# A change to a kernel

A Trainium2 kernel in raw Bass. Each change is traced through the code before it is run; then its result is given, and at the end why.

## The inputs

From the reference program:

~~~python
kernel_name = 'mk_early_fusion_d1_tok_img1024_r4_38bcdd'
~~~

The reference program's inputs, by name, type and shape:

~~~text
x: float32 [64, 3, 84, 84]
txt: float32 [64, 77, 256]
L0_tok_W: float32 [768, 256]
L0_attn_Wq: float32 [256, 256]
L0_attn_Wk: float32 [256, 256]
L0_attn_Wv: float32 [256, 256]
L0_attn_gq: float32 [16]
L0_attn_gk: float32 [16]
L0_attn_Wo: float32 [256, 256]
L0_attn_bo: float32 [256]
L0_attn_ln_w: float32 [256]
L0_attn_ln_b: float32 [256]
L0_ffn_Wg: float32 [256, 8]
L0_ffn_W1: float32 [8, 256, 1024]
L0_ffn_b1: float32 [8, 1024]
L0_ffn_W2: float32 [8, 1024, 256]
L0_ffn_b2: float32 [8, 256]
~~~

## The kernel

This version passes the check below. Parts that the changes do not touch are left out, as marked.

~~~python
from contextlib import ExitStack
import numpy as np
import concourse.bass as bass
from concourse import mybir
F32 = mybir.dt.float32
BF16 = mybir.dt.bfloat16
I32 = mybir.dt.int32
U32 = mybir.dt.uint32
ALU = mybir.AluOpType
ACT = mybir.ActivationFunctionType
AX = mybir.AxisListType
P = 128
B, C_IN, IMG, PATCH = 64, 3, 84, 16
GRID = IMG // PATCH
N_PATCH = GRID * GRID
N_TXT = 77
N = N_PATCH + N_TXT
D = 256
KC = D // P
FLAT = C_IN * PATCH * PATCH
FLATC = FLAT // P
TOKENS = B * N
HEADS, HD = 16, 16
THRESH, SHARP = 0.29514, 15.0
LN_EPS, NORM_EPS = 1e-05, 1e-12
E, F = 8, 1024
FC = F // P
CAP = 2 * 2 * TOKENS // E
PAIR = 2
SLOTS = B // PAIR
GROUP = 4
GB = GROUP * PAIR
BIAS_PARTS = 3
HALF = HEADS // 2
QKV = 2 * D + D + 2 * HEADS
# ... lines 36 to 38 left out
TILE, PARTS = 256, 2
# ... lines 40 to 43 left out
ROWS = 2 * TOKENS
# ... lines 45 to 47 left out
NQK, NV2, NV1, NR2, NCOLS = 0, 2 * PAIR * HEADS, 2 * PAIR * HEADS + PAIR, 2 * PAIR * HEADS + 2 * PAIR, 2 * PAIR * HEADS + 3 * PAIR
class Steps:
    def __init__(self, eng, sem, per_round=0):
        self.eng, self.sem, self.n, self.base, self.per_round = eng, sem, 0, 0, per_round
    def mark(self, ins):
        self.n += 1
        return ins.then_inc(self.sem, 1)
    def settle(self):
        self.eng.wait_ge(self.sem, self.base + self.n)
    def do(self, ins):
        self.mark(ins)
        self.settle()
# ... lines 60 to 64 left out
    at = steps.n if steps else 0
# ... lines 66 to 78 left out
    for (sem, _), value in zip(waits, values):
# ... lines 80 to 89 left out
        yield steps.mark(nc.vector.scalar_tensor_tensor(out=t, in0=t, scalar=-0.5, in1=x, op0=ALU.mult, op1=ALU.mult))
        last = nc.vector.scalar_tensor_tensor(out=y, in0=t, scalar=1.5, in1=y, op0=ALU.add, op1=ALU.mult)
        yield steps.mark(last) if n < NEWTON_ROUNDS - 1 else last.then_inc(done, 1)
def prepare_and_tokenise(nc, m, dram):
    DEPTH, LOADS = 4, -(-B * N_PATCH // P)
    width = lambda c: min(P, B * N_PATCH - P * c)
    with ExitStack() as ctx:
        sb = lambda n, s, d: ctx.enter_context(nc.sbuf_tensor(n, s, d))
        sem = lambda n: ctx.enter_context(nc.semaphore(n))
# ... lines 99 to 112 left out
        bias = sb("bias", [P, E * D // P], F32)
# ... lines 114 to 120 left out
        ps_tok = [ctx.enter_context(nc.psum_tensor(f"ps_tok{i}", [P, 512], F32)) for i in range(2)]
        ps_bias = ctx.enter_context(nc.psum_tensor("ps_bias", [P, 512], F32))
# ... lines 123 to 141 left out
        def load(eng, c):
            cols = width(c)
            eng.dma_start(pat[:, c % DEPTH].rearrange("p f n -> p (f n)")[:, 0:FLATC * cols],
                          dram["patches"][:, FLATC * P * c:FLATC * P * c + FLATC * cols]).then_inc(pat_in[c % DEPTH], 16)
# ... lines 146 to 200 left out
        def _(pe):
            for c in range(LOADS):
# ... lines 203 to 213 left out
                if c == 6:
                    pe.wait_ge(ln_b_ready, 1)
                    for kc in range(KC):
                        mm = nc.tensor.matmul(ps_bias[:, :], ln_b_cols[:, kc, :], w_raw[:, kc, :], start=kc == 0, stop=kc == KC - 1)
                    mm.then_inc(bias_done, 1)
        @block.vector
        def _(dve):
# ... lines 221 to 223 left out
            def split_biases():
                dve.wait_ge(w_in, 16 * 10)
                dve.wait_ge(consts_in, 16 * 2)
                for i in range(3):
                    rest = bias if i == 0 else bias_rest
                    ins = nc.vector.tensor_copy(bias_parts[:, i], rest[:])
# ... lines 230 to 269 left out
            for half in range(2):
# ... lines 271 to 274 left out
                if half == 0:
                    dve.wait_ge(hi_ready, 1)
                    nc.vector.tensor_tensor(chunk(pat_lo, 0), chunk(pat, 0), chunk(pat_hi, 0), ALU.subtract).then_inc(lo_ready, 1)
            for c in range(1, LOADS):
# ... lines 279 to 281 left out
                nc.vector.tensor_tensor(chunk(pat_lo, c), chunk(pat, c), chunk(pat_hi, c), ALU.subtract).then_inc(lo_ready, 1)
# ... lines 283 to 295 left out
def plan_tiles(nc, m, st, small, large):
# ... lines 297 to 301 left out
    first, second, count, halves, full, begin, end, v_start, v_left, rest = [room(E) for _ in range(10)]
    whole_i = room(E).bitcast(I32)
    before = room(E * E).rearrange("p (a b) -> p a b", a=E)
# ... lines 305 to 322 left out
        st.do(v.scalar_tensor_tensor(out=v_start, in0=begin, scalar=float(-size), in1=v_start, op0=ALU.mult, op1=ALU.add))
        st.do(v.scalar_tensor_tensor(out=v_left, in0=begin, scalar=float(size), in1=v_left, op0=ALU.mult, op1=ALU.add))
# ... lines 325 to 343 left out
    st.do(v.tensor_tensor(full, end, begin, ALU.subtract))
    st.do(v.tensor_tensor(v_start, m.centre_e, first, ALU.subtract))
    st.do(v.tensor_copy(v_left, count))
    assign(slice(0, FULL), TILE)
    st.do(v.scalar_tensor_tensor(out=halves, in0=full, scalar=-2.0, in1=halves, op0=ALU.mult, op1=ALU.add))
    queue(halves)
    st.do(v.tensor_scalar(rest, full, float(TILE), None, ALU.mult))
    st.do(v.tensor_tensor(v_start, m.centre_e, first, ALU.subtract))
    st.do(v.tensor_tensor(v_start, v_start, rest, ALU.add))
    st.do(v.tensor_tensor(v_left, count, rest, ALU.subtract))
    assign(slice(FULL, TILES), P)
    st.do(v.tensor_tensor(start, start, rows, ALU.add))
    st.do(v.tensor_tensor(left, left, rows, ALU.subtract))
    for h in range(PARTS):
        st.do(v.tensor_tensor(m.valid[:, :, h], left, m.pos_p[:, h:h + 1].to_broadcast([P, TILES]), ALU.is_gt))
# ... lines 359 to 365 stand in the diff
    with ExitStack() as ctx:
# ... lines 367 to 373 stand in the diff
        inv = sb("inv", [P, 2, NCOLS], F32)
        inv_t = sb("inv_t", [P, NCOLS], F32)
# ... lines 376 to 387 stand in the diff
        gate_q = sb("gate_q", [P, PAIR, HEADS, HD], F32)
# ... lines 389 to 395 stand in the diff
        mask1 = sb("mask1", [P, GB, E], F32)
        mask2 = sb("mask2", [P, GB, E], F32)
        ex = sb("ex", [P, GB, E], F32)
        sg = sb("sg", [P, 2, GB, E], F32)
        top = sb("top", [P, GB, 8], F32)
        masks = sb("masks", [P, GB, 2, E], BF16)
# ... lines 402 to 407 left out
        bT, bQK0, bQK1, bV, bKT, bC = [pb(n) for n in ("bT", "bQK0", "bQK1", "bV", "bKT", "bC")]
        bS = ctx.enter_context(nc.psum_tensor("bS", [P, 2, 512], F32))
        bQK = [bQK0, bQK1]
        xT_ps = bT[:, 0:PAIR * KC * N].rearrange("p (b k n) -> p b k n", b=PAIR, k=KC)
        qkT_ps = bKT[:, 0:2 * KC * N].rearrange("p (c n) -> p c n", c=2 * KC)
        lg_ps = bT[:, 4 * N:4 * N + PAIR * E]
# ... lines 414 to 425 stand in the diff
            return lambda lag, count: 0 <= s - lag < count
        def run(eng, slot):
            for s in range(TOTAL):
                slot(s, s % RING, known(s))
        def tok_of(s):
            v = dram["tok"].rearrange("(g b n) d -> g n b d", b=PAIR, n=N_PATCH)
            return v[bass.ds(s, 1)].rearrange("o n b d -> (o n) b d")
        def txt_of(s):
            v = dram["txt"].rearrange("(g b) n d -> g n b d", b=PAIR)
            return v[bass.ds(s, 1)].rearrange("o n b d -> (o n) b d")
        def rows_of(t, s):
            v = t[0:TOKENS, :].rearrange("(g b n) d -> g n b d", b=PAIR, n=N)
# ... lines 438 to 447 stand in the diff
                    if late(s, 1):
# ... lines 449 to 464 stand in the diff
            def transposes(src, done):
                for b in range(PAIR):
# ... lines 467 to 476 stand in the diff
                for kc in range(KC):
                    mm = nc.tensor.matmul(out, lhsT[:, b, kc, :], w[:, kc, cols], start=first and kc == 0, stop=kc == KC - 1, skip_group_check=not first)
                return mm
            def ranks():
                mk = masks[0:N].rearrange("n b c e -> n (b c e)")
                add = lambda out, lhs, rhs, first, last: nc.tensor.matmul(out, lhs, rhs, start=first, stop=last, skip_group_check=True)
# ... lines 483 to 485 left out
                for b in range(GB):
                    mm = add(count_ps, m.ones[0:N, :], mk[:, b * W:(b + 1) * W], b == 0, b == GB - 1)
                mm.then_inc(q["pos_done"], GROUP)
            def slot(s, k, ok):
                p, a, o, r = s - PROJ, s - ATT, s - OUT, s - ROUTE
                has_p, has_a, has_o, has_r = ok(PROJ, SLOTS), ok(ATT, SLOTS), ok(OUT, SLOTS), ok(ROUTE, SLOTS)
                def turn(b):
                    n = 2 * a + b
                    pe.wait_ge(q["qn_ready"], n + 1)
                    if b == 0 and k == PLACE_AT and ok(PLACE, SLOTS):
                        pe.wait_ge(q["pos_read"], s - 1 - ROUTE)
                    if late(n, 1):
                        pe.wait_ge(q["qkT_ready"], n)
                    for c in range(2 * KC):
                        mm = nc.tensor.transpose(qkT_ps[:, c, :], qn[0:N, b, c * P:(c + 1) * P], m.ident_f[0:N, 0:N])
                    mm.then_inc(q["qkT_done"], 1)
                def scores(pair, b, half):
                    n = 2 * pair + b
                    pe.wait_ge(q["qkT_ready"], n + 1)
                    if late(n, 1) or half:
                        pe.wait_ge(q["sig_ready"], 2 * n + half)
                    for c in range(KC):
                        for odd in range(2):
                            for u in range(2):
                                first = 2 * HD * (2 * half + u)
# ... lines 511 to 517 stand in the diff
                        pe.wait_ge(q["gate_q_ready"], pair + 1)
                    if late(n, 1):
                        pe.wait_ge(q["c_ready"], n)
                    for kc in range(KC):
                        mm = nc.tensor.matmul(bC[:, (2 + kc) * N:(3 + kc) * N], gate_q[0:N, b].rearrange("n h d -> n (h d)")[:, kc * P:(kc + 1) * P],
                                              m.ident_f[0:N, 0:N], start=True, stop=True, skip_group_check=True)
                    if b == 0:
                        pe.wait_ge(q["vgate_ready"], pair + 1)
                    pe.wait_ge(q["sig_ready"], 2 * n + 2)
                    for c in range(KC):
                        for odd in range(2):
                            for j in range(4):
                                mm = nc.tensor.matmul(bC[32 * j:32 * j + 32, c * N:(c + 1) * N], v_pad[0:N, b, 4 * c + j, odd:odd + 2, :].rearrange("n x d -> n (x d)"),
                                                      sig[0:N, b, j // 2, j % 2, 2 * c + odd, :], start=odd == 0, stop=odd == 1, skip_group_check=True)
                    mm.then_inc(q["col_done"], 1)
                def project_qk(b):
                    if b == 0:
                        pe.wait_ge(q["x1T_hi"], p + 1)
                        pe.wait_ge(q["x1T_lo"], p + 1)
# ... lines 537 to 586 stand in the diff
                                     skip_group_check=True)
                    pe.wait_ge(q["c_ready"], 2 * o + 2)
                    for b in range(PAIR):
# ... lines 590 to 606 stand in the diff
                    ranks()
            run(pe, slot)
        @block.scalar
        def _(act):
            def slot(s, k, ok):
                p, a, o = s - PROJ, s - ATT, s - OUT
                has_p, has_a, has_o = ok(PROJ, SLOTS), ok(ATT, SLOTS), ok(OUT, SLOTS)
                def keep_turned(b):
# ... lines 615 to 621 stand in the diff
                    n = 2 * p + b
                    act.wait_ge(q["v_done"], n + 1)
                    if late(p, 1) and b == 0:
                        act.wait_ge(q["vgate_ready"], p)
# ... lines 626 to 632 stand in the diff
                                         bias=sig_bias[0:N, :], scale=SHARP).then_inc(q["sig_ready"], 1)
                def keep_gates(pair, b):
                    n = 2 * pair + b
                    act.wait_ge(q["col_done"], n + 1)
                    if late(n, 1):
                        act.wait_ge(q["c_ready"], n)
                    nc.scalar.copy(cg[:], bC[:, 2 * N:4 * N].rearrange("p (k n) -> p k n", n=N)).then_inc(q["cg_ready"], 1)
                def squares_of(b):
                    act.wait_ge(q["qk_done"], 2 * p + b + 1)
                    if b == 0:
# ... lines 643 to 654 stand in the diff
                    if late(r, 1):
# ... lines 656 to 688 stand in the diff
        def _(pool):
            nc.gpsimd.memset(sig_bias[:], -THRESH * SHARP).then_inc(q["bias_set"], 1)
            nc.gpsimd.memset(v_pad[:], 0.0).then_inc(q["pad_zero"], 1)
            pool.wait_ge(q["pad_zero"], 1)
            def scatter(c, k, ok, b):
                if ok(PLACE, SLOTS):
                    first = (k - PLACE) % RING
                    wait_before_dma(pool, (q["pad_zero"], 1), (q["entry_ready"], c + (GROUP - first)))
                    for i in range(2):
                        nc.gpsimd.indirect_dma_start(dram["table"], bass.IndirectOffsetOnAxis(ap=slot_i[0:N, PAIR * first + b, i:i + 1], axis=0),
                                                     entry[0:N, PAIR * first + b, i, :], None).then_inc(q["scattered"], 16)
            def slot(s, k, ok):
                p, a, o, c = s - PROJ, s - ATT, s - OUT, s - PLACE
                if k != PLACE_AT:
                    scatter(c, k, ok, 0)
                if ok(ATT, SLOTS):
                    pool.wait_ge(q["gate_ready"], a + 1)
                    if late(a, 1):
                        pool.wait_ge(q["col_done"], 2 * a)
                    for b in range(PAIR):
                        ins = nc.gpsimd.tensor_tensor(
                            v_pad[0:N, b, :, 0:3:2, :], vg[0:N, b, 0:D].rearrange("n (j u d) -> n j u d", u=2, d=HD),
                            gate[0:N, b, HEADS:].rearrange("n (j u) -> n j u", u=2).unsqueeze(3).to_broadcast([N, HALF, 2, HD]), ALU.mult)
                    ins.then_inc(q["vgate_ready"], 1)
# ... lines 713 to 717 left out
                if ok(0, SLOTS):
                    pool.wait_ge(q["w_hi_ready"], s + 1)
                    nc.gpsimd.tensor_tensor(m.w_ffn_lo[:, bass.ds(s, 1)].rearrange("p o c -> p (o c)"), w_stage[:],
                                            m.w_ffn_hi[:, bass.ds(s, 1)].rearrange("p o c -> p (o c)"), ALU.subtract).then_inc(q["w_lo_ready"], 1)
# ... lines 722 to 724 left out
        def _(dve):
# ... lines 726 to 739 left out
            def route():
# ... lines 741 to 746 left out
                yield v.tensor_tensor(X, L, wide(col(0)), ALU.subtract).then_inc(q["ex_ready"], GROUP)
            def read_ranks(done):
                dve.wait_ge(q["pos_done"], done)
                st.mark(v.tensor_copy(sums[:], count_ps))
                v.tensor_tensor(places[0:N].rearrange("n b c e -> n b (c e)"), rank_ps[0:N, :].rearrange("n (b w) -> n b w", w=W),
                                m.placed[0:N].unsqueeze(1).to_broadcast([N, GB, W]), ALU.add).then_inc(q["pos_read"], GROUP)
            def place(s):
# ... lines 754 to 760 left out
                yield st.mark(v.tensor_tensor(places[0:N], places[0:N], both(m.sign[0:N]), ALU.mult))
                st.mark(v.tensor_tensor(EX, EX, sg[0:N, 0], ALU.mult))
                yield st.mark(v.tensor_tensor(places[0:N], places[0:N], both(m.centre[0:N]), ALU.add))
                st.mark(v.tensor_reduce(col(2), EX, AX.X, ALU.add))
                yield st.mark(v.tensor_tensor(places[0:N], places[0:N], masks[0:N], ALU.mult))
                st.mark(v.tensor_tensor(EX, EX, M2, ALU.mult))
                if late(s, PLACE + GROUP):
                    dve.wait_ge(q["scattered"], 64 * (s - PLACE))
                yield st.mark(v.tensor_reduce(slot_f[0:N], places[0:N], AX.X, ALU.add))
                st.mark(v.tensor_reduce(col(3), EX, AX.X, ALU.add))
                st.mark(v.reciprocal(col(2), col(2)))
                yield st.mark(v.tensor_copy(slot_i[0:N], slot_f[0:N]))
                st.mark(v.tensor_scalar(col(6), col(2), 1e-9, None, ALU.add))
                st.mark(v.tensor_tensor(col(3), col(3), col(2), ALU.mult))
                yield st.mark(v.tensor_copy(entry[0:N, :, :, 0], m.token_id[0:N].unsqueeze(2).to_broadcast([N, GB, 2])))
                yield st.mark(v.tensor_tensor(col(6), col(6), col(3), ALU.add))
                st.mark(v.tensor_scalar(m.token_id[0:N], m.token_id[0:N], float(GB * N), None, ALU.add))
                yield st.mark(v.reciprocal(col(6), col(6)))
                yield v.tensor_tensor(entry[0:N, :, :, 1], top[0:N, :, 2:4], col(6).to_broadcast([N, GB, 2]), ALU.mult).then_inc(q["entry_ready"], GROUP)
# ... lines 780 to 787 stand in the diff
                    v.tensor_tensor(qn[0:N, b].rearrange("n (h d) -> n h d", d=HD), bQK[b][0:N, :].rearrange("n (h d) -> n h d", d=HD),
                                    now[:, NQK + b * 2 * HEADS:NQK + (b + 1) * 2 * HEADS].unsqueeze(2).to_broadcast([N, 2 * HEADS, HD]),
                                    ALU.mult).then_inc(q["qn_ready"], 1)
                def sum_squares(b):
                    dve.wait_ge(q["sq_ready"], 2 * p + b + 1)
                    at = NQK + b * 2 * HEADS
                    st.mark(v.tensor_reduce(squares[0:N, at:at + 2 * HEADS], qk_sq[0:N, b].rearrange("n (h d) -> n h d", d=HD), AX.X, ALU.add))
                def gate_collapse(pair, b):
                    n = 2 * pair + b
                    dve.wait_ge(q["cg_ready"], n + 1)
# ... lines 798 to 841 stand in the diff
                    chains.append(route())
                if k == PLACE_AT and ok(PLACE, SLOTS):
                    chains.append(place(s))
                st.settle()
                in_turn(st, *chains)
                if has_r:
                    if k == CHOOSE_AT and ok(PLACE - 1, SLOTS):
                        dve.wait_ge(q["ex_ready"], s - ROUTE)
# ... lines 850 to 900 stand in the diff
            dve.wait_ge(q["qkT_done"], 2 * SLOTS)
            st.settle()
            plan_tiles(nc, m, st, qn[:].rearrange("p b c -> p (b c)"), qk_sq[:].rearrange("p b c -> p (b c)"))
            st.settle()
def expert_tiles(nc, m, dram):
    UP, DOWN = 1, 2
    TOTAL = TILES + DOWN
    LOOP_FROM, UNROLL = 4, 2
    with ExitStack() as ctx:
        sb = lambda n, s, d: ctx.enter_context(nc.sbuf_tensor(n, s, d))
        sem = lambda n: ctx.enter_context(nc.semaphore(n))
        pb = lambda n: ctx.enter_context(nc.psum_tensor(n, [P, 512], F32))
# ... lines 913 to 920 left out
        xT = sb("xT", [P, 2, 2, KC, TILE], BF16)
# ... lines 922 to 931 left out
        q = {n: sem(n) for n in names}
# ... lines 933 to 935 left out
        late = lambda v, n: not isinstance(v, int) or v >= n
# ... lines 937 to 951 left out
        def _(sp):
            sp.wait_ge(q["b2_zero"], 1)
            sp.dma_start(b2_rows[0:BIAS_PARTS].rearrange("p e d -> p (e d)"), dram["bias_parts"]).then_inc(q["b2_in"], 16)
            def slot(s, k, ok):
                if ok(0, TILES):
# ... lines 957 to 960 left out
                    sp.dma_start(tab[:, k % 2, 0:n], dram["table"][bass.ds(start, P * n), :].rearrange("(h p) c -> p h c", p=P)).then_inc(tab_in[k % 2], 16)
# ... lines 962 to 964 left out
        def _(pool):
# ... lines 966 to 971 left out
            def slot(s, k, ok):
                d = s - DOWN
                if ok(0, TILES):
                    wait_before_dma(pool, (q["b2_in"], 16), (q["ids_ready"], s + 1), *([(q["turned"], s - 1)] if late(s, 2) else []))
# ... lines 976 to 983 left out
        def _(pe):
            pe.wait_ge(q["b2_in"], 16)
            def slot(s, k, ok):
# ... lines 987 to 989 left out
                if ok(UP, TILES):
# ... lines 991 to 994 left out
                    for c in range(KC):
                        for h in range(row_parts(u)):
                            mm = nc.tensor.transpose(x_ps[:, c, h * P:(h + 1) * P], x[:, (k - UP) % 2, h, c * P:(c + 1) * P], m.ident_f)
                    mm.then_inc(q["turned"], 1)
                if ok(DOWN, TILES):
                    at = k % 2
                    if late(d, 2):
                        pe.wait_ge(q["y_ready"], d - 1)
                    for h in range(row_parts(d)):
# ... lines 1004 to 1006 left out
                        for f in range(FC):
                            if h == 0 and f % 2 == 0:
                                pe.wait_ge(q["act_ready"], (FC // 2) * d + f // 2 + 1)
                            for a, w in ((act_hi, m.w_ffn_hi), (act_lo, m.w_ffn_hi), (act_hi, m.w_ffn_lo)):
                                rhs = w[:, bass.ds(2 * e_down + (2 * E + f // 4), 1), (f % 4) * D:(f % 4 + 1) * D].rearrange("p o d -> p (o d)")
                                mm = nc.tensor.matmul(out, a[:, at, f, rows], rhs, start=False, stop=f == FC - 1 and w is m.w_ffn_lo)
                    mm.then_inc(q["down_done"], 1)
                if ok(UP, TILES):
                    at = (k - UP) % 2
                    pe.wait_ge(q["xT_hi"], u + 1)
                    pe.wait_ge(q["xT_lo"], u + 1)
                    for b in range(FC // 2):
                        if late(u, 1):
                            pe.wait_ge(q["gelu_ready"], (FC // 2) * (u - 1) + b + 1)
                        for f in range(2):
                            parts = [(p, w, kc) for kc in range(KC) for p, w in ((0, m.w_ffn_hi), (1, m.w_ffn_hi), (0, m.w_ffn_lo))]
                            for i, (p, w, kc) in enumerate(parts):
                                lhs = w[:, bass.ds(2 * e_up + kc, 1), (2 * b + f) * P:(2 * b + f + 1) * P].rearrange("p o d -> p (o d)")
                                mm = nc.tensor.matmul(bH[b][:, f * TILE:f * TILE + P * row_parts(u)], lhs, xT[:, at, p, kc, 0:P * row_parts(u)],
# ... lines 1026 to 1029 left out
        def _(act):
            def slot(s, k, ok):
                u = s - UP
                if ok(UP, TILES):
                    at = (k - UP) % 2
# ... lines 1035 to 1038 left out
                    cols = slice(0, P * row_parts(u))
                    nc.scalar.copy(xT[:, at, 0, :, cols], x_ps[:, :, cols]).then_inc(q["xT_hi"], 1)
                    for b in range(FC // 2):
# ... lines 1042 to 1044 left out
                        for f in range(2):
                            ins = nc.scalar.activation(act_f[:, 2 * b + f, cols], bH[b][:, f * TILE:f * TILE + P * row_parts(u)], ACT.Gelu,
# ... lines 1047 to 1121 left out
        sb = lambda n, s, d: ctx.enter_context(nc.sbuf_tensor(n, s, d))
        self.w_ffn_hi = sb("w_ffn_hi", [P, WCHUNKS, WCH], BF16)
        self.w_ffn_lo = sb("w_ffn_lo", [P, WCHUNKS, WCH], BF16)
        self.w_hi = sb("w_hi", [P, KC, QKV], BF16)
        self.w_lo = sb("w_lo", [P, KC, QKV], BF16)
        self.w_out = sb("w_out", [P, KC, D], F32)
        self.w_gate = sb("w_gate", [P, KC, E], F32)
# ... lines 1129 to 1138 left out
        at = {}
# ... lines 1140 to 1146 left out
        self.below, self.tile_no, self.odd = at["below"], at["tile_no"], at["odd"]
def build(nc, dram):
    dram = dict(dram)
    dram["tok"] = nc.dram_tensor("tok_rows", [B * N_PATCH, D], F32, kind="Internal").ap()
    dram["bias_parts"] = nc.dram_tensor("bias_part_rows", [3, E * D], BF16, kind="Internal").ap()
    dram["xln"] = nc.dram_tensor("xln_rows", [TOKENS, D], F32, kind="Internal").ap()
    dram["table"] = nc.dram_tensor("table_rows", [E * ROWS, 2], F32, kind="Internal").ap()
# ... lines 1154 to 1188 left out
    dram = {k[3:]: nc.dram_tensor(k, v.shape, mybir.dt.from_np(v.dtype), kind="ExternalInput").ap() for k, v in arrays.items()}
# ... lines 1190 to 1193 left out
~~~

## The check

Each version is built for the chip and then run in the instruction-level simulator with its race detector on. The run must end, and the outputs must be finite and agree with the reference within bounds. A version can fail by a data race, a semaphore race, a deadlock, NaN or inf, wrong values, a read of memory that it has not written, or a refusal by the build. The simulator fills memory that was never written with NaN and refuses most reads of bytes that still belong to an earlier tile. The race detector takes semaphore waits and drains, with what follows from them, as order. Queue order serves between TensorE's matmuls and transposes, except in the row-tile case below; on another engine it does not order a compute instruction's write after an earlier compute instruction's read, whatever the distance. It also counts as data races, when nothing orders them, two engines on one PSUM bank and 32-partition quadrant, reads included; two matmuls from different row tiles of one tiling mode into one bank and quadrant; and two Pool instructions in which different Q7 cores both read or both write the same 16 partitions, the cores being counted from each operand's start partition. A wait on an engine's compute instruction covers its earlier compute instructions. Most reads of SBUF or PSUM bytes last written under another tensor's name are refused, padding included.

## Change 1, to the kernel above

~~~diff
--- before.py
+++ after.py
@@ -359,7 +359,7 @@
     st.do(v.tensor_copy(m.tile_info[:, 0, :], expert))
     st.do(v.tensor_copy(m.tile_info[:, 1, :], start))
 def fusion_attention(nc, m, dram):
-    PROJ, ATT, OUT, NORM, ROUTE, PLACE = 1, 2, 3, 4, 5, 10
+    PROJ, ATT, OUT, ROUTE, PLACE = 2, 3, 4, 5, 10
     TOTAL = SLOTS + PLACE
     RING = GROUP
     CHOOSE_AT, PLACE_AT = (PLACE - 1) % RING, PLACE % RING
@@ -367,7 +367,8 @@
         sb = lambda n, s, d: ctx.enter_context(nc.sbuf_tensor(n, s, d))
         sem = lambda n: ctx.enter_context(nc.semaphore(n))
         pb = lambda n: ctx.enter_context(nc.psum_tensor(n, [P, 512], F32))
-        h = sb("h", [P, RING, PAIR, D], F32)
+        h = sb("h", [P, 2, PAIR, D], F32)
+        h_again = sb("h_again", [P, 2, PAIR, D], F32)
         stats = sb("stats", [P, 2, PAIR, 6], F32)
         mv = sb("mv", [P, 2, PAIR, 2], F32)
         squares = sb("squares", [P, NCOLS], F32)
@@ -376,12 +377,13 @@
         x1 = sb("x1", [P, PAIR, D], F32)
         x2 = sb("x2", [P, PAIR, D], F32)
         qk_sq = sb("qk_sq", [P, PAIR, 2 * D], F32)
-        x1T = sb("x1T", [P, PAIR, 2, KC, N], BF16)
+        x1T = sb("x1T", [P, 2, PAIR, 2, KC, N], BF16)
         qn = sb("qn", [P, PAIR, 2 * D], F32)
         qkT = sb("qkT", [P, PAIR, 2 * KC, N], F32)
         odd_qT = sb("odd_qT", [P, PAIR, KC, N], F32)
         ln_scale = sb("ln_scale", [P, PAIR], F32)
-        ln_undo = sb("ln_undo", [P, 2, PAIR], F32)
+        ln_undo = sb("ln_undo", [P, RING, PAIR], F32)
+        x2_shift = sb("x2_shift", [P, PAIR], F32)
         sig = sb("sig", [P, PAIR, 2, 2, KC * 2, N], F32)
         vg = sb("vg", [P, PAIR, D + 2 * HEADS], F32)
         gate = sb("gate", [P, PAIR, 2 * HEADS], F32)
@@ -389,7 +391,7 @@
         v_pad = sb("v_pad", [P, PAIR, HALF, 3, HD], F32)
         cg = sb("cg", [P, KC, N], F32)
         cT = sb("cT", [P, PAIR, KC, N], F32)
-        h2 = sb("h2", [P, PAIR, D], F32)
+        h2 = sb("h2", [P, 2, PAIR, D], F32)
         x2T = sb("x2T", [P, PAIR, KC, N], F32)
         w_stage = sb("w_stage", [P, WCH], F32)
         logits = sb("logits", [P, GB, E], F32)
@@ -414,12 +416,14 @@
         W = 2 * E
         rank_ps, count_ps = bKT[:, 0:GB * W], bKT[:, GB * W:(GB + 1) * W]
         names = """x1_ready x1T_done x1T_hi x1T_lo qk_done v_done v_copied sq_ready inv_ready
-            qn_ready qkT_done qkT_ready score_done sig_ready gate_ready gate_q_ready vgate_ready
-            col_done cg_ready c_ready wo_done h2_ready out_stored x2_ready xln_stored x2T_done x2T_ready lg_done
+            qn_ready qkT_done qkT_ready score_done sig_ready gate_ready gate_q_ready x2_shift_ready vgate_ready
+            col_done cg_ready c_ready wo_done h2_ready x2_ready xln_stored x2T_done x2T_ready lg_done
             lg_read masks_ready pos_done pos_read entry_ready scattered w_loaded w_hi_ready w_lo_ready dve_steps2
             pad_zero bias_set ex_ready sg_ready""".split()
         q = {n: sem(n) for n in names}
-        h_loaded = [sem(f"h_loaded{i}") for i in range(RING)]
+        h_loaded = [sem(f"h_loaded{i}") for i in range(2)]
+        out_stored = [sem(f"out_stored{i}") for i in range(2)]
+        h_again_loaded = [sem(f"h_again_loaded{i}") for i in range(2)]
         block = ctx.enter_context(nc.Block())
         late = lambda x, n: x >= n
         def known(s):
@@ -438,10 +442,11 @@
             return v[bass.ds(s, 1)].rearrange("o n b d -> (o n) b d")
         @block.sync
         def _(sp):
-            def load_h(g, k):
-                sp.dma_start(h[0:N_PATCH, k], tok_of(g)).then_inc(h_loaded[k], 16)
-                sp.dma_start(h[N_PATCH:N, k], txt_of(g)).then_inc(h_loaded[k], 16)
-            load_h(0, 0)
+            def load(dst, g, loaded):
+                sp.dma_start(dst[0:N_PATCH, g % 2], tok_of(g)).then_inc(loaded[g % 2], 16)
+                sp.dma_start(dst[N_PATCH:N, g % 2], txt_of(g)).then_inc(loaded[g % 2], 16)
+            load(h, 0, h_loaded)
+            load(h, 1, h_loaded)
             def slot(s, k, ok):
                 o = s - OUT
                 if ok(0, SLOTS):
@@ -449,16 +454,20 @@
                         sp.wait_ge(q["w_hi_ready"], s)
                         sp.wait_ge(q["w_lo_ready"], s)
                     sp.dma_start(w_stage[:], dram["w_ffn"][bass.ds(s, 1)].rearrange("o p c -> p (o c)")).then_inc(q["w_loaded"], 16)
-                if ok(NORM, SLOTS):
-                    sp.wait_ge(q["x2_ready"], s - NORM + 1)
-                    sp.dma_start(rows_of(dram["xln"], s - NORM), x2[0:N]).then_inc(q["xln_stored"], 16)
                 if ok(OUT, SLOTS):
                     sp.wait_ge(q["h2_ready"], o + 1)
-                    sp.dma_start(rows_of(dram["out"], o), h2[0:N]).then_inc(q["out_stored"], 16)
-                if ok(-1, SLOTS):
-                    load_h(s + 1, (k + 1) % RING)
+                    sp.dma_start(rows_of(dram["out"], o), h2[0:N, o % 2]).then_inc(out_stored[o % 2], 16)
+                if ok(OUT - 2, SLOTS):
+                    load(h_again, o + 2, h_again_loaded)
+                if ok(-2, SLOTS):
+                    sp.wait_ge(q["x1_ready"], s + 1)
+                    load(h, s + 2, h_loaded)
+                if ok(OUT, SLOTS):
+                    sp.wait_ge(q["x2_ready"], o + 1)
+                    sp.dma_start(rows_of(dram["xln"], o), x2[0:N]).then_inc(q["xln_stored"], 16)
             run(sp, slot)
-            sp.wait_ge(q["out_stored"], 16 * SLOTS)
+            for i in range(2):
+                sp.wait_ge(out_stored[i], 16 * SLOTS // 2)
             sp.wait_ge(q["xln_stored"], 16 * SLOTS)
         @block.tensor
         def _(pe):
@@ -467,10 +476,10 @@
                     for kc in range(KC):
                         mm = nc.tensor.transpose(xT_ps[:, b, kc, :], src[0:N, b, kc * P:(kc + 1) * P], m.ident_f[0:N, 0:N])
                 mm.then_inc(done, 1)
-            def product(out, xT, b, hi, lo, cols, first=True):
+            def product(out, at, b, hi, lo, cols, first=True):
                 parts = [(x, w, kc) for kc in range(KC) for x, w in ((0, hi), (1, hi), (0, lo))]
                 for i, (x, w, kc) in enumerate(parts):
-                    mm = nc.tensor.matmul(out, xT[:, b, x, kc, :], w[:, kc, cols], start=first and i == 0, stop=i == len(parts) - 1,
+                    mm = nc.tensor.matmul(out, x1T[:, at, b, x, kc, :], w[:, kc, cols], start=first and i == 0, stop=i == len(parts) - 1,
                                           skip_group_check=not first)
                 return mm
             def exact(out, lhsT, b, w, cols, first=True):
@@ -511,7 +520,8 @@
                                 rows = slice(first, first + HD * (1 + odd))
                                 mm = nc.tensor.matmul(bS[0:N, u, (2 * c + odd) * N:(2 * c + odd + 1) * N], qkT[rows, b, KC + c, :],
                                                       (odd_qT if odd else qkT)[rows, b, c, :], start=True, stop=True)
-                    mm.then_inc(q["score_done"], 1)
+                                if c == KC - 1 and odd:
+                                    mm.then_inc(q["score_done"], 1)
                 def collapse(pair, b):
                     n = 2 * pair + b
                     if b == 0:
@@ -537,50 +547,24 @@
                     if late(p, 1):
                         pe.wait_ge(q["qn_ready"], 2 * p + b - 1)
                     nc.tensor.matmul(bQK[b][0:N, :], m.ones[:, 0:N], m.bias_rows[:, 0:GATE_AT], start=True, stop=False, skip_group_check=True)
-                    product(bQK[b][0:N, :], x1T, b, m.w_hi, m.w_lo, slice(0, 2 * D), first=False).then_inc(q["qk_done"], 1)
+                    product(bQK[b][0:N, :], p % 2, b, m.w_hi, m.w_lo, slice(0, 2 * D), first=False).then_inc(q["qk_done"], 1)
                 def project_v(b):
                     n = 2 * p + b
                     if late(n, 1):
                         pe.wait_ge(q["v_copied"], n)
-                    if b == 0 and ok(OUT + 1, SLOTS):
-                        pe.wait_ge(q["h2_ready"], o)
-                    product(bV[0:N, 0:D + 2 * HEADS], x1T, b, m.w_hi, m.w_lo, slice(2 * D, QKV))
+                    if b == 0 and has_o:
+                        pe.wait_ge(q["h2_ready"], o + 1)
+                    product(bV[0:N, 0:D + 2 * HEADS], p % 2, b, m.w_hi, m.w_lo, slice(2 * D, QKV))
                     nc.tensor.matmul(bV[0:N, D:D + 2 * HEADS], m.ones[:, 0:N], m.bias_rows[:, GATE_AT:OUT_AT], start=False, stop=True,
                                      skip_group_check=True).then_inc(q["v_done"], 1)
                 if has_a:
                     turn(0)
                 if has_p:
                     project_qk(0)
-                if has_o:
-                    scores(o, 1, 1)
-                if has_p:
-                    project_qk(1)
-                if has_r:
-                    pe.wait_ge(q["x2_ready"], r + 1)
-                    if has_p:
-                        pe.wait_ge(q["x1T_lo"], p + 1)
-                        pe.wait_ge(q["x1T_hi"], p + 1)
-                    elif ok(ROUTE + 1, SLOTS):
-                        pe.wait_ge(q["lg_read"], r)
-                    transposes(x2, q["x2T_done"])
-                if has_a:
-                    turn(1)
+                if has_a:
                     scores(a, 0, 0)
                 if has_o:
-                    collapse(o, 1)
-                if has_r:
-                    pe.wait_ge(q["x2T_ready"], r + 1)
-                    for b in range(PAIR):
-                        mm = exact(lg_ps[0:N, b * E:(b + 1) * E], x2T, b, m.w_gate, slice(0, E))
-                    mm.then_inc(q["lg_done"], 1)
-                if has_p:
-                    project_v(0)
-                if has_a:
-                    scores(a, 0, 1)
-                if has_p:
-                    project_v(1)
-                if has_o:
-                    pe.wait_ge(q["v_copied"], 2 * p + 2 if has_p else 2 * SLOTS)
+                    pe.wait_ge(q["v_copied"], 2 * min(p, SLOTS))
                     if late(o, 1) and not has_p:
                         pe.wait_ge(q["h2_ready"], o)
                     nc.tensor.matmul(bV[0:N, :], m.ones[:, 0:N], m.bias_rows[:, OUT_AT:BIASES].unsqueeze(1).to_broadcast([P, PAIR, D]), start=True, stop=False,
@@ -590,17 +574,40 @@
                         mm = exact(bV[0:N, b * D:(b + 1) * D], cT, b, m.w_out, slice(0, D), first=False)
                     mm.then_inc(q["wo_done"], 1)
                 if has_a:
+                    scores(a, 0, 1)
+                if has_p:
+                    project_qk(1)
+                if has_a:
+                    turn(1)
+                    collapse(a, 0)
                     scores(a, 1, 0)
+                if has_r:
+                    pe.wait_ge(q["x2_ready"], r + 1)
+                    if late(s, 1):
+                        pe.wait_ge(q["x1T_lo"], min(s, SLOTS))
+                    if late(r, 1):
+                        pe.wait_ge(q["lg_read"], r)
+                    transposes(x2, q["x2T_done"])
+                if has_p:
+                    project_v(0)
+                if has_a:
+                    scores(a, 1, 1)
+                if has_r:
+                    pe.wait_ge(q["x2T_ready"], r + 1)
+                    for b in range(PAIR):
+                        mm = exact(lg_ps[0:N, b * E:(b + 1) * E], x2T, b, m.w_gate, slice(0, E))
+                    mm.then_inc(q["lg_done"], 1)
+                if has_p:
+                    project_v(1)
+                if has_a:
+                    collapse(a, 1)
                 if ok(0, SLOTS):
                     pe.wait_ge(q["x1_ready"], s + 1)
                     if has_r:
                         pe.wait_ge(q["lg_read"], r + 1)
                     elif late(s, 1):
                         pe.wait_ge(q["x1T_lo"], s)
-                        pe.wait_ge(q["x1T_hi"], s)
                     transposes(x1, q["x1T_done"])
-                if has_a:
-                    collapse(a, 0)
                 if k == CHOOSE_AT and ok(PLACE - 1, SLOTS):
                     pe.wait_ge(q["masks_ready"], s - ROUTE)
                     pe.wait_ge(q["qkT_ready"], 2 * a + 2 if has_a else 2 * SLOTS)
@@ -615,7 +622,7 @@
                     n = 2 * a + b
                     act.wait_ge(q["qkT_done"], n + 1)
                     if late(n, 2):
-                        act.wait_ge(q["score_done"], 2 * n - 2)
+                        act.wait_ge(q["score_done"], 4 * n - 4)
                     nc.scalar.copy(qkT[:, b], qkT_ps)
                     nc.scalar.activation(odd_qT[:, b], qkT_ps[:, 0:KC], ACT.Copy, scale=m.odd).then_inc(q["qkT_ready"], 1)
                 def keep_v(b):
@@ -626,7 +633,8 @@
                     nc.scalar.copy(vg[0:N, b], bV[0:N, 0:D + 2 * HEADS]).then_inc(q["v_copied"], 1)
                 def resonance(pair, b, half):
                     n = 2 * pair + b
-                    act.wait_ge(q["score_done"], 2 * n + half + 1)
+                    for u in range(2):
+                        act.wait_ge(q["score_done"], 4 * n + 2 * half + u + 1)
                     if late(n, 2) and half == 0:
                         act.wait_ge(q["col_done"], n - 1)
                     nc.scalar.activation(sig[0:N, b, half].rearrange("n u j t -> n u (j t)"), bS[0:N, :, 0:4 * N], ACT.Sigmoid,
@@ -643,12 +651,29 @@
                         if late(p, 1):
                             act.wait_ge(q["inv_ready"], s)
                     nc.scalar.activation(qk_sq[0:N, b], bQK[b][0:N, :], ACT.Square).then_inc(q["sq_ready"], 1)
+                def keep_x2(b):
+                    if b == 0:
+                        act.wait_ge(q["x2_shift_ready"], o + 1)
+                        if late(o, 1):
+                            act.wait_ge(q["xln_stored"], 16 * o)
+                            act.wait_ge(q["x2T_done"], o)
+                    ins = nc.scalar.activation(x2[0:N, b], h2[0:N, o % 2, b], ACT.Identity, bias=x2_shift[0:N, b:b + 1],
+                                               scale=inv[0:N, k % 2, NV2 + b:NV2 + b + 1])
+                    if b == PAIR - 1:
+                        ins.then_inc(q["x2_ready"], 1)
                 if has_a:
                     keep_turned(0)
                 if has_p:
                     squares_of(0)
-                if has_o:
-                    resonance(o, 1, 1)
+                if has_a:
+                    resonance(a, 0, 0)
+                    resonance(a, 0, 1)
+                if has_p:
+                    squares_of(1)
+                if has_a:
+                    keep_turned(1)
+                    keep_gates(a, 0)
+                    resonance(a, 1, 0)
                 if ok(ROUTE, SLOTS):
                     r = s - ROUTE
                     act.wait_ge(q["x2T_done"], r + 1)
@@ -656,33 +681,28 @@
                         act.wait_ge(q["lg_done"], r)
                     nc.scalar.copy(x2T[:], xT_ps).then_inc(q["x2T_ready"], 1)
                 if has_p:
-                    squares_of(1)
-                if has_a:
-                    keep_turned(1)
-                    resonance(a, 0, 0)
-                if has_o:
-                    keep_gates(o, 1)
-                if has_p:
                     keep_v(0)
                 if has_a:
-                    resonance(a, 0, 1)
+                    resonance(a, 1, 1)
                 if has_p:
                     keep_v(1)
                 if ok(0, SLOTS):
                     act.wait_ge(q["w_loaded"], 16 * (s + 1))
                     nc.scalar.copy(m.w_ffn_hi[:, bass.ds(s, 1)].rearrange("p o c -> p (o c)"), w_stage[:]).then_inc(q["w_hi_ready"], 1)
+                if has_o:
+                    keep_x2(0)
+                    keep_x2(1)
+                if has_a:
+                    keep_gates(a, 1)
+                if ok(0, SLOTS):
                     act.wait_ge(q["x1T_done"], s + 1)
-                    if late(s, 1):
-                        act.wait_ge(q["v_done"], 2 * s)
-                    nc.scalar.copy(x1T[:, :, 0], xT_ps).then_inc(q["x1T_hi"], 1)
-                if has_a:
-                    keep_gates(a, 0)
+                    if late(s, 2):
+                        act.wait_ge(q["v_done"], 2 * s - 2)
+                    nc.scalar.copy(x1T[:, s % 2, :, 0], xT_ps).then_inc(q["x1T_hi"], 1)
                 if k == CHOOSE_AT and ok(PLACE - 1, SLOTS):
                     act.wait_ge(q["ex_ready"], s - ROUTE)
                     nc.scalar.activation(sg[0:N, 0], ex[0:N], ACT.Sigmoid)
                     nc.scalar.activation(sg[0:N, 1], ex[0:N], ACT.Sigmoid, scale=-1.0).then_inc(q["sg_ready"], GROUP)
-                if has_a:
-                    resonance(a, 1, 0)
             act.wait_ge(q["bias_set"], 1)
             run(act, slot)
         @block.gpsimd
@@ -780,8 +800,7 @@
             def slot(s, k, ok):
                 p, a, o, r = s - PROJ, s - ATT, s - OUT, s - ROUTE
                 has_p, has_a, has_o, has_r = ok(PROJ, SLOTS), ok(ATT, SLOTS), ok(OUT, SLOTS), ok(ROUTE, SLOTS)
-                t, has_n = s - NORM, ok(NORM, SLOTS)
-                now, was, undo = inv[0:N, k % 2], inv[0:N, (k + 1) % 2], ln_undo[0:N, k % 2]
+                now, was = inv[0:N, k % 2], inv[0:N, (k + 1) % 2]
                 def normalise(b):
                     if late(p, 1):
                         dve.wait_ge(q["qkT_done"], 2 * p + b - 1)
@@ -798,44 +817,59 @@
                     if b == 0 and late(pair, 1):
                         dve.wait_ge(q["wo_done"], pair)
                     v.tensor_tensor(cT[:, b], bC[:, 0:2 * N].rearrange("p (k n) -> p k n", n=N), cg[:], ALU.mult).then_inc(q["c_ready"], 1)
+                if ok(1, SLOTS):
+                    dve.wait_ge(q["x1T_hi"], s)
+                    v.tensor_tensor(x1T[:, (s - 1) % 2, :, 1], xT_ps, x1T[:, (s - 1) % 2, :, 0], ALU.subtract).then_inc(q["x1T_lo"], 1)
+                if has_o:
+                    gate_collapse(o, 1)
                 if has_a:
                     dve.wait_ge(q["v_copied"], 2 * a + 2)
                     st.mark(v.tensor_tensor(gate[0:N], vg[0:N, :, D:], was[:, NQK:NV2].rearrange("n (b h) -> n b h", b=PAIR), ALU.mult))
                 if ok(0, SLOTS):
-                    dve.wait_ge(h_loaded[k], (s - k) * (32 // RING) + 32)
+                    dve.wait_ge(h_loaded[s % 2], 32 * (s // 2 + 1))
                     for b in range(PAIR):
-                        st.mark(v.bn_stats(stats[0:N, 0, b], h[0:N, k, b]))
+                        st.mark(v.bn_stats(stats[0:N, 0, b], h[0:N, s % 2, b]))
+                if has_a:
                     st.settle()
+                    v.tensor_copy(gate_q[0:N], gate[0:N, :, 0:HEADS].unsqueeze(3).to_broadcast([N, PAIR, HEADS, HD])).then_inc(q["gate_q_ready"], 1)
+                    v.tensor_tensor(gate[0:N, :, HEADS:], gate[0:N, :, HEADS:], ln_undo[0:N, a % RING].unsqueeze(2).to_broadcast([N, PAIR, HEADS]),
+                                    ALU.mult).then_inc(q["gate_ready"], 1)
+                if has_o:
+                    dve.wait_ge(q["wo_done"], o + 1)
+                    dve.wait_ge(h_again_loaded[o % 2], 32 * (o // 2 + 1))
+                    if late(o, 2):
+                        dve.wait_ge(q["x2_ready"], o - 1)
+                        dve.wait_ge(out_stored[o % 2], 16 * (o // 2))
+                    v.tensor_tensor(h2[0:N, o % 2], bV[0:N, :].rearrange("n (b d) -> n b d", b=PAIR), h_again[0:N, o % 2],
+                                    ALU.add).then_inc(q["h2_ready"], 1)
+                    dve.wait_ge(q["h2_ready"], o + 1)
+                    for b in range(PAIR):
+                        st.mark(v.bn_stats(stats[0:N, 1, b], h2[0:N, o % 2, b]))
                 if has_p:
                     sum_squares(0)
+                st.settle()
                 if ok(0, SLOTS):
                     for b in range(PAIR):
                         st.mark(v.bn_aggr(mv[0:N, 0, b], stats[0:N, 0, b]))
+                if has_o:
+                    for b in range(PAIR):
+                        st.mark(v.bn_aggr(mv[0:N, 1, b], stats[0:N, 1, b]))
+                st.settle()
+                if ok(0, SLOTS):
+                    st.mark(v.tensor_scalar(squares[0:N, NV1:NR2], mv[0:N, 0, :, 1], LN_EPS, None, ALU.add))
+                if has_o:
+                    st.mark(v.tensor_scalar(squares[0:N, NV2:NV1], mv[0:N, 1, :, 1], LN_EPS, None, ALU.add))
                 if ok(0, SLOTS):
                     st.settle()
-                    st.mark(v.tensor_scalar(squares[0:N, NV1:NR2], mv[0:N, 0, :, 1], LN_EPS, None, ALU.add))
+                    st.do(v.reciprocal(squares[0:N, NR2:NCOLS], squares[0:N, NV1:NR2]))
+                    st.do(v.tensor_tensor(squares[0:N, NR2:NCOLS], squares[0:N, NR2:NCOLS], mv[0:N, 0, :, 1], ALU.mult))
+                    st.mark(v.tensor_scalar(squares[0:N, NR2:NCOLS], squares[0:N, NR2:NCOLS], LN_EPS, None, ALU.add))
                 if has_p:
                     sum_squares(1)
-                if ok(0, SLOTS):
-                    st.settle()
-                    st.mark(v.reciprocal(squares[0:N, NR2:NCOLS], squares[0:N, NV1:NR2]))
-                if has_a:
-                    st.settle()
-                    v.tensor_tensor(gate[0:N, :, HEADS:], gate[0:N, :, HEADS:], undo.unsqueeze(2).to_broadcast([N, PAIR, HEADS]),
-                                    ALU.mult).then_inc(q["gate_ready"], 1)
-                if ok(0, SLOTS):
-                    st.settle()
-                    st.mark(v.tensor_tensor(squares[0:N, NR2:NCOLS], squares[0:N, NR2:NCOLS], mv[0:N, 0, :, 1], ALU.mult))
-                if has_o:
-                    gate_collapse(o, 1)
-                if has_p:
                     st.settle()
                     st.mark(v.tensor_scalar(squares[0:N, NQK:NV2], squares[0:N, NQK:NV2], NORM_EPS * NORM_EPS, None, ALU.max))
-                if ok(0, SLOTS):
-                    st.settle()
-                    st.mark(v.tensor_scalar(squares[0:N, NR2:NCOLS], squares[0:N, NR2:NCOLS], LN_EPS, None, ALU.add))
                 chains = []
-                if ok(0, SLOTS) or has_p or has_n:
+                if ok(0, SLOTS) or has_p or has_o:
                     chains.append(inverse_sqrt(nc, st, q["inv_ready"], now, squares[0:N], inv_t[0:N]))
                 if k == CHOOSE_AT and ok(PLACE - 1, SLOTS):
                     dve.wait_ge(q["lg_read"], s - ROUTE)
@@ -850,51 +884,29 @@
                     dve.wait_ge(q["lg_done"], r + 1)
                     at = slice(PAIR * ((k - ROUTE) % RING), PAIR * ((k - ROUTE) % RING + 1))
                     v.tensor_copy(logits[0:N, at], lg_ps[0:N, :].rearrange("n (b e) -> n b e", e=E)).then_inc(q["lg_read"], 1)
-                if ok(0, SLOTS) or has_p or has_n:
+                if ok(0, SLOTS) or has_p or has_o:
                     dve.wait_ge(q["inv_ready"], s + 1)
+                if has_o:
+                    if late(o, 1):
+                        dve.wait_ge(q["x2_ready"], o)
+                    v.scalar_tensor_tensor(out=x2_shift[0:N], in0=mv[0:N, 1, :, 0], scalar=-1.0, in1=now[:, NV2:NV1],
+                                           op0=ALU.mult, op1=ALU.mult).then_inc(q["x2_shift_ready"], 1)
                 if ok(0, SLOTS):
+                    st.mark(v.tensor_tensor(ln_undo[0:N, s % RING], now[:, NR2:NCOLS], squares[0:N, NR2:NCOLS], ALU.mult))
                     st.mark(v.tensor_tensor(ln_scale[0:N], now[:, NV1:NR2], now[:, NR2:NCOLS], ALU.mult))
-                    st.do(v.tensor_tensor(undo, now[:, NR2:NCOLS], squares[0:N, NR2:NCOLS], ALU.mult))
+                if has_p:
+                    normalise(0)
+                if has_a:
+                    gate_collapse(a, 0)
+                if has_p:
+                    normalise(1)
+                if ok(0, SLOTS):
+                    st.settle()
                     if late(s, 1):
                         dve.wait_ge(q["x1T_done"], s)
                     for b in range(PAIR):
-                        ins = v.tensor_scalar(x1[0:N, b], h[0:N, k, b], mv[0:N, 0, b, 0:1], ln_scale[0:N, b:b + 1], ALU.subtract, ALU.mult)
+                        ins = v.tensor_scalar(x1[0:N, b], h[0:N, s % 2, b], mv[0:N, 0, b, 0:1], ln_scale[0:N, b:b + 1], ALU.subtract, ALU.mult)
                     ins.then_inc(q["x1_ready"], 1)
-                if has_n:
-                    if late(t, 1):
-                        dve.wait_ge(q["xln_stored"], 16 * t)
-                        dve.wait_ge(q["x2T_done"], t)
-                    for b in range(PAIR):
-                        ins = v.tensor_scalar(x2[0:N, b], h2[0:N, b], mv[0:N, 1, b, 0:1], now[:, NV2 + b:NV2 + b + 1], ALU.subtract, ALU.mult)
-                    ins.then_inc(q["x2_ready"], 1)
-                if has_p:
-                    normalise(0)
-                    normalise(1)
-                if has_a:
-                    dve.wait_ge(q["gate_ready"], a + 1)
-                    v.tensor_copy(gate_q[0:N], gate[0:N, :, 0:HEADS].unsqueeze(3).to_broadcast([N, PAIR, HEADS, HD])).then_inc(q["gate_q_ready"], 1)
-                if has_o:
-                    dve.wait_ge(q["wo_done"], o + 1)
-                    if late(o, 1):
-                        dve.wait_ge(q["x2_ready"], o)
-                        dve.wait_ge(q["out_stored"], 16 * o)
-                    v.tensor_tensor(h2[0:N], bV[0:N, :].rearrange("n (b d) -> n b d", b=PAIR), h[0:N, (k - OUT) % RING],
-                                    ALU.add).then_inc(q["h2_ready"], 1)
-                    dve.wait_ge(q["h2_ready"], o + 1)
-                    for b in range(PAIR):
-                        st.mark(v.bn_stats(stats[0:N, 1, b], h2[0:N, b]))
-                    st.settle()
-                if ok(0, SLOTS):
-                    dve.wait_ge(q["x1T_hi"], s + 1)
-                    v.tensor_tensor(x1T[:, :, 1], xT_ps, x1T[:, :, 0], ALU.subtract).then_inc(q["x1T_lo"], 1)
-                if has_o:
-                    for b in range(PAIR):
-                        st.mark(v.bn_aggr(mv[0:N, 1, b], stats[0:N, 1, b]))
-                if has_a:
-                    gate_collapse(a, 0)
-                if has_o:
-                    st.settle()
-                    st.mark(v.tensor_scalar(squares[0:N, NV2:NV1], mv[0:N, 1, :, 1], LN_EPS, None, ALU.add))
                 if k == CHOOSE_AT and ok(PLACE - 1, SLOTS):
                     read_ranks(s - ROUTE)
             run(dve, slot)
~~~

### Trace

**Step 1, the hunks.**
1. The stage lags become PROJ=2, ATT=3, OUT=4. NORM goes; ROUTE=5 and PLACE=10 stay.
2. `h` shrinks to 2 buffers. `h_again` (2), a second x1T buffer, `ln_undo` with RING entries, `x2_shift` and a second `h2` buffer are new.
3. `x2_shift_ready` is new. `out_stored`, `h_loaded` and `h_again_loaded` become lists of two.
4. SP: two preloads, `load(h_again, o+2)`, `load(h, s+2)` after x1_ready, and the xln store moves to the OUT stage.
5. PE: the body is reordered, and score_done rises twice per `scores`.
6. ACT: the body is reordered, `keep_x2` is new, and the x1T parity and waits change.
7. DVE: the body is reordered; x1T_lo moves to the next slot, h2 moves early, x2_shift replaces the x2 block.

N=102 and SLOTS=32. In slot s: p=s-2, a=s-3, o=s-4, r=s-5.

**Step 2, score_done.** `if c == KC - 1 and odd: mm.then_inc` fires for u=0 and u=1, so 2 per half and 4 per n. `resonance` waits for 4n+2half+1 and then +2. For n=0, half=1 these are 3 and 4. `keep_turned` waits for 4n-4, which is everything through n-2, the last user of `qkT[:, b]`. Could the two increments swap, since u=0 and u=1 are different row tiles? The TensorE page of the Trainium skill states that matmuls start and complete in program order, and the second wait takes both counts anyway. The tiles write different banks (`bS[0:N, u, ...]`). Half 1 writes those banks from rows 64 and 96 only after `sig_ready` 2n+half. Closed.

**Step 3, bT.** Slot s, PE: the x2 transposes wait for x2_ready r+1, `x1T_lo` min(s,32) and lg_read r. The gate matmuls wait for x2T_ready. The x1 transposes wait for `lg_read` r+1, or x1T_lo s when r is absent. The DVE read of `xT_ps` for x1T_lo now happens at the top of slot s+1. Is it overtaken? At s=6 the x2 transposes wait for x1T_lo 6, the count reached by the read for s=5. At s=4 no r exists and the x1 transposes wait for x1T_lo 4. ACT's read comes before DVE's through `x1T_hi`, so dropping the separate hi wait loses nothing.

**Step 4, x1T parity.** ACT writes `x1T[:, s % 2, :, 0]` after v_done 2s-2, which covers pair s-2, the buffer's last reader. DVE writes the low half of (s-1)%2 after x1T_hi s. PE reads p%2 after x1T_hi and x1T_lo p+1 = s-1, both reached by slot s-1. In slot 2 pair 0 needs count 1, made in slot 1. Every byte read is written first.

**Step 5, bV.** The output projection waits for v_copied 2·min(p,32); at s=35 that is 64. The next `project_v(0)` waits for h2_ready o+1, DVE's read. Without p, `h2_ready` o guards the bank. `project_v(1)` waits for v_copied 2p+1. No engine pair is left open.

**Step 6, bQK, bKT, bC.** `project_qk(b)` waits for qn_ready 2p+b-1. `turn` waits for qkT_ready n. `collapse` waits for c_ready n, and `keep_gates` for col_done n+1 and c_ready n. `gate_collapse(o,1)` in slot s supplies c_ready 2a, needed by `collapse(a,0)`; `gate_collapse(a,0)` supplies 2a+1 for `collapse(a,1)`. Ranks wait for qkT_ready, and the next turn(0) for pos_read. The counts agree.

**Step 7, deadlock, middle slot s=10 (p=8, a=7, o=6, r=5).**
- DVE: x1T_hi 10 and cg_ready 14 come from slot 9. h2 needs wo_done 7. PE reaches it after turn(0), project_qk(0) and scores(7,0,0), and needs c_ready 14, just made.
- DVE sum_squares(0) needs squares_of(0), which needs only project_qk(0). sum_squares(1) needs ACT past resonance(7,0,1), which follows the output projection on PE. That projection needs nothing later from DVE.
- PE collapse(7,0) needs gate_q_ready 8 and vgate_ready 8, both led by DVE instructions before h2.
- lg_done 6 needs the x2T copy, which needs the x2 transposes (x2_ready 6 from slot 9), after scores(7,1,0). project_v(0) needs h2_ready 7, already made.
- DVE then issues x2_shift, normalise(0) and gate_collapse(7,0). ACT's keep_x2 and keep_gates(7,1), and PE's collapse(7,1), follow. x1 is next; the x1 transposes feed ACT's last copy.
- SP waits for h2_ready, x1_ready and x2_ready in the order they appear. w_loaded is issued first in its slot.

No cycle appears. At the end, s=35, gate_collapse(31,1) takes cg_ready 64 from slot 34.

**Step 8, loads and stores.** h_loaded[s%2] needs 32·(s//2+1), from two DMAs of 16. The next load to that buffer follows x1_ready s+1, after both DVE reads, so no foreign increment can meet the wait. h_again for pair g is issued in slot g+2 and read in slot g+4; the refill follows h2_ready of the same parity. Partitions 0:25 and 25:102 together cover 0:N. h2[o%2] is rewritten after x2_ready o-1 and `out_stored[o % 2]` 16·(o//2), where one store is in flight at a time. The final waits are 256 each, for 16 stores each.

**Step 9, x2.** `x2_shift` = -mean·inv, and Identity gives inv·h2 + shift, the old value. Bias and scale are [N,1] SBUF operands, legal for ACT. `x2_shift_ready` covers DVE's earlier h2 and inv writes. x2 is overwritten after xln_stored 16·o and x2T_done o. x2_shift is overwritten after x2_ready o. The ACT read of inv parity k%2 is covered by that same wait in slot s+1, before slot s+2 writes it.

**Step 10, DVE overwrites without an st mark.** The x2_shift read of `mv[0:N, 1]` comes before the next bn_aggr. The bn_stats marks and the unconditional `st.settle()` lie between, and a wait covers earlier instructions. For `gate`, gate_ready follows the gate_q copy and reaches DVE again through Pool, keep_v's `vgate_ready` and v_copied 2a+2. The same chain covers `ln_undo[a % RING]`, rewritten in slot a+4. `gate_q` is freed through cg_ready 2o+2, after col_done. `was` is slot s-1, whose p equals this a: right values.

**Step 11, squares and space.** Columns of `squares` not yet written in early slots rest on left-out lines, as before; slot 0 already lacked the NQK columns. The NR2 chain is settled at each link. SBUF grows by 1632+2048 bytes plus about 24, while `h` and `h_again` together equal the old `h`. The whole total cannot be formed from the printed lines.

**Step 12, weighing.** No access or count was left without an ordering line. The riskiest new access is the delayed DVE read of `xT_ps` in the next slot, closed by `pe.wait_ge(q["x1T_lo"], min(s, SLOTS))`. What remains is SBUF space and left-out lines. The forecast is that the version passes.

Verdict before the run: it passes the check (chance of passing: 83 in 100).

### Result

The version passed the check. It also gave the right result on a Trainium2 chip.

## Why change 1 passed

A near version failed with a semaphore race:

~~~text
SemaphoreRace: DVE (I-8802) waits for semaphore $145 out_stored >= 16, which can be met by SP (I-649) (incremented it to 16) and also by SP (I-661) (incremented it to 32): on hardware the wait may pass after either.
~~~

From that version to this one:

~~~diff
--- before.py
+++ after.py
@@ -418,9 +418,10 @@
         names = """x1_ready x1T_done x1T_hi x1T_lo qk_done v_done v_copied sq_ready inv_ready
             qn_ready qkT_done qkT_ready score_done sig_ready gate_ready gate_q_ready x2_shift_ready vgate_ready
-            col_done cg_ready c_ready wo_done h2_ready out_stored x2_ready xln_stored x2T_done x2T_ready lg_done
+            col_done cg_ready c_ready wo_done h2_ready x2_ready xln_stored x2T_done x2T_ready lg_done
             lg_read masks_ready pos_done pos_read entry_ready scattered w_loaded w_hi_ready w_lo_ready dve_steps2
             pad_zero bias_set ex_ready sg_ready""".split()
         q = {n: sem(n) for n in names}
         h_loaded = [sem(f"h_loaded{i}") for i in range(2)]
+        out_stored = [sem(f"out_stored{i}") for i in range(2)]
         h_again_loaded = [sem(f"h_again_loaded{i}") for i in range(2)]
         block = ctx.enter_context(nc.Block())
@@ -456,5 +457,5 @@
                 if ok(OUT, SLOTS):
                     sp.wait_ge(q["h2_ready"], o + 1)
-                    sp.dma_start(rows_of(dram["out"], o), h2[0:N, o % 2]).then_inc(q["out_stored"], 16)
+                    sp.dma_start(rows_of(dram["out"], o), h2[0:N, o % 2]).then_inc(out_stored[o % 2], 16)
                 if ok(OUT - 2, SLOTS):
                     load(h_again, o + 2, h_again_loaded)
@@ -466,5 +467,6 @@
                     sp.dma_start(rows_of(dram["xln"], o), x2[0:N]).then_inc(q["xln_stored"], 16)
             run(sp, slot)
-            sp.wait_ge(q["out_stored"], 16 * SLOTS)
+            for i in range(2):
+                sp.wait_ge(out_stored[i], 16 * SLOTS // 2)
             sp.wait_ge(q["xln_stored"], 16 * SLOTS)
         @block.tensor
@@ -838,5 +840,5 @@
                     if late(o, 2):
                         dve.wait_ge(q["x2_ready"], o - 1)
-                        dve.wait_ge(q["out_stored"], 16 * (o - 1))
+                        dve.wait_ge(out_stored[o % 2], 16 * (o // 2))
                     v.tensor_tensor(h2[0:N, o % 2], bV[0:N, :].rearrange("n (b d) -> n b d", b=PAIR), h_again[0:N, o % 2],
                                     ALU.add).then_inc(q["h2_ready"], 1)
~~~

The place most easily broken is the reuse of the two `h2` buffers. With two buffers, two stores of the output can be in flight at once. DVE overwrites `h2[0:N, o % 2]` while the store of pair o-1 may still run, so it must know that the store of pair o-2 has ended.

The near version counted both stores on one semaphore and waited for `16 * (o - 1)`. At o=2 that is 16, and the message says that 16 could be met by SP (I-649), which took the count to 16, or by SP (I-661), which took it to 32. Those are the stores of pairs 0 and 1, since only this `dma_start` raises `out_stored`, once for each pair. The wait could then pass with pair 0's store still reading `h2`.

This version gives each buffer its own count: `then_inc(out_stored[o % 2], 16)` and `dve.wait_ge(out_stored[o % 2], 16 * (o // 2))`. At o=2 the wait is for 16 on semaphore 0, which only pair 0's store has raised; pair 2's store follows `h2_ready` 3, made after the wait. The message shows the hazard, and the Trainium skill's DMA page states the rule: one semaphore per in-flight slot.

The old kernel had one `h2` and waited for `16 * o`, so one store was in flight.

The trace in hindsight. The forecast was right. Step 8 decided it: `out_stored[o % 2]` with 16·(o//2), "where one store is in flight at a time", and final waits of 256, for 16 stores on each semaphore; both recount correctly. Step 11's sizes hold too, and `h` with `h_again` equals the old `h`: x1T adds 2·2·2·102·2 = 1632, h2 adds 2·256·4 = 2048, `ln_undo` 16 and `x2_shift` 8. Step 7's "needs only project_qk(0)" omits `act.wait_ge(q["inv_ready"], s)` in `squares_of(0)`, which is harmless because DVE makes that count in slot s-1. Step 11 left SBUF space and the early columns of `squares` to left-out lines; the pass settles both.

To carry over. When a buffer that a DMA reads is doubled, so that two of its stores can be in flight, check that every increment that a reuse's wait does not count is ordered after that wait or after the increments that it counts; here a semaphore for each buffer gives this.
